# A change to a kernel

A Trainium2 kernel in raw Bass. Each change is traced through the code before it is run; then its result is given, and at the end why.

## The inputs

From the reference program:

~~~python
kernel_name = 'mk_seq_preln_d1_jaxref_r4_629980'
_drawn_inputs = setup_inputs
def setup_inputs(seed: int=0):
    np.random.seed(seed)
    _w = jnp.asarray
    def _L0_attn_setup():
        import jax, jax.numpy as jnp
        import numpy as np
        HID = 512
        HEADS = 16
        HD = HID // HEADS
        EPS = 1e-06
        def _heads(x, b, s):
            return x.reshape(b, s, HEADS, HD).transpose(0, 2, 1, 3)
        key = jax.random.key(seed)
        ks = jax.random.split(key, 9)
        s = 1.0 / np.sqrt(HID)
        return {'hidden_states': jax.random.normal(ks[0], (4, 1024, HID), jnp.float32), 'q_w': jax.random.normal(ks[1], (HID, HID), jnp.float32) * s, 'q_b': jnp.zeros((HID,), jnp.float32), 'k_w': jax.random.normal(ks[2], (HID, HID), jnp.float32) * s, 'k_b': jnp.zeros((HID,), jnp.float32), 'v_w': jax.random.normal(ks[3], (HID, HID), jnp.float32) * s, 'v_b': jnp.zeros((HID,), jnp.float32), 'o_w': jax.random.normal(ks[4], (HID, HID), jnp.float32) * s, 'o_b': jnp.zeros((HID,), jnp.float32)}
    _L0_attn_in = _L0_attn_setup()
    def _L0_ffn_setup():
        import math
        import jax, jax.numpy as jnp
        import numpy as np
        NUM_EXPERTS = 8
        TOP_K = 2
        CAP_FACTOR = 1.25
        D_MODEL = 512
        D_HIDDEN = 2048
        B, S = (4, 512)
        key = jax.random.key(seed)
        ks = jax.random.split(key, 6)
        x = jax.random.normal(ks[0], (B, S, D_MODEL), dtype=jnp.float32)
        gating_w = jax.random.normal(ks[1], (D_MODEL, NUM_EXPERTS), dtype=jnp.float32) * (1.0 / math.sqrt(D_MODEL))
        w1 = jax.random.normal(ks[2], (NUM_EXPERTS, D_MODEL, D_HIDDEN), dtype=jnp.float32) * (1.0 / math.sqrt(D_MODEL))
        b1 = jnp.zeros((NUM_EXPERTS, D_HIDDEN), dtype=jnp.float32)
        w2 = jax.random.normal(ks[3], (NUM_EXPERTS, D_HIDDEN, D_MODEL), dtype=jnp.float32) * (1.0 / math.sqrt(D_HIDDEN))
        b2 = jnp.zeros((NUM_EXPERTS, D_MODEL), dtype=jnp.float32)
        return {'x': x, 'gating_w': gating_w, 'w1': w1, 'b1': b1, 'w2': w2, 'b2': b2}
    _L0_ffn_in = _L0_ffn_setup()
    _d = {'L0_attn_hidden_states': _L0_attn_in['hidden_states'], 'L0_attn_q_w': _L0_attn_in['q_w'], 'L0_attn_q_b': _L0_attn_in['q_b'], 'L0_attn_k_w': _L0_attn_in['k_w'], 'L0_attn_k_b': _L0_attn_in['k_b'], 'L0_attn_v_w': _L0_attn_in['v_w'], 'L0_attn_v_b': _L0_attn_in['v_b'], 'L0_attn_o_w': _L0_attn_in['o_w'], 'L0_attn_o_b': _L0_attn_in['o_b'], 'L0_ffn_gating_w': _L0_ffn_in['gating_w'], 'L0_ffn_w1': _L0_ffn_in['w1'], 'L0_ffn_b1': _L0_ffn_in['b1'], 'L0_ffn_w2': _L0_ffn_in['w2'], 'L0_ffn_b2': _L0_ffn_in['b2']}
    _x0 = _d['L0_attn_hidden_states']
    _d['L0_attn_hidden_states'] = jax.random.normal(jax.random.fold_in(jax.random.key(seed), 1), (4, 1024, 512), dtype=_x0.dtype)
    del _x0
    return _d
def setup_inputs(seed=0):
    import zlib
    import numpy as np
    out = dict(_drawn_inputs(seed))
    spreads = {'L0_attn_q_b': (0.0, 0.685),
     'L0_attn_k_b': (0.0, 0.8),
     'L0_attn_v_b': (0.0, 0.1),
     'L0_attn_o_b': (0.0, 0.1),
     'L0_ffn_b1': (0.0, 0.1),
     'L0_ffn_b2': (0.0, 0.1)}
    factors = {'L0_attn_q_w': 3.376}
    for name, (base, spread) in spreads.items():
        noise = np.random.default_rng([zlib.crc32(name.encode()), seed]).standard_normal(out[name].shape)
        drawn = base * np.exp(spread * noise) if base else spread * noise
        out[name] = jnp.asarray(drawn.astype(out[name].dtype))
    for name, factor in factors.items():
        out[name] = (out[name] * factor).astype(out[name].dtype)
    return out
~~~

## The kernel

This version passes the check below. Parts that the changes do not touch are left out, as marked.

~~~python
from contextlib import ExitStack
import concourse.bass as bass
from concourse import mybir
F32 = mybir.dt.float32
F32R = mybir.dt.float32r
I32 = mybir.dt.int32
ALU = mybir.AluOpType
ACT = mybir.ActivationFunctionType
AX = mybir.AxisListType
P = 128
HEAD_DIM = 32
LN_EPS = 1e-5
# ... lines 13 to 16 left out
PAD = 1024
PAD_SLOTS = 512
def moe_block(nc, x_in, wq_t, bq, wk_t, bk, wv_t, bv, wo_t, bo, gate_w, w1, b1, w2, b2, out):
    B, S, D = x_in.shape
    E, _, HID = w1.shape
    T = B * S
    NT = S // P
    NTILES = B * NT
    KC = D // P
    G = KC
    HPG = P // HEAD_DIM
    CAP = T * TOP_K * CAPACITY_NUM // (E * CAPACITY_DEN)
    STRIDE = CAP + P
    SLOTS = E * STRIDE
    BT = 4
    TT = BT * P
    MC = HID // P
    PAIRS = MC // 2
    HB = S // 512
    R = NT * E
    TPE = 3
    XRING = 4
    RRING = 3
    QUADS = 4
# ... lines 41 to 44 left out
    normed = nc.dram_tensor("normed", [T + PAD, D], F32).ap()
    normed_t = normed[0:T, :].rearrange("(b t p) d -> b t p d", b=B, p=P)
    normed_quads = normed.rearrange("t (b r) -> (t b) r", b=QUADS)
    QUAD = P // QUADS
    x_quads = nc.dram_tensor("x_quads", [NTILES, QUADS * P * P], F32).ap()
    a_quads = nc.dram_tensor("a_quads", [NTILES, QUADS * P * P], F32).ap()
    table = nc.dram_tensor("slot_table", [SLOTS + PAD_SLOTS, 2], F32).ap()
    ctx = ExitStack()
    with ctx:
        def sb(name, shape, dt=F32, scope=ctx):
            return scope.enter_context(nc.sbuf_tensor(name, shape, dt))
        def sem(name):
            return ctx.enter_context(nc.semaphore(name))
# ... lines 58 to 62 left out
        ident = sb("ident", [P, P])
        plan_f = sb("plan_f", [P, 10, E + 1])
        half_i = sb("half_i", [P, E], I32)
        early = sb("early", [P, 1])
        plan = sb("plan", [P, E], I32)
        FOURS, EXTRA, BEFORE, PACKED, COUNT, THREES, WHOLE, FIRST, ALL, SHORT = range(10)
        rows_f = sb("rows_f", [P, 4, E, TPE])
        jgrid = sb("jgrid", [P, E, TPE])
        rows = sb("rows", [P, E + 1, TPE, 2], I32)
        grid_i = sb("grid_i", [P, 2, E, TPE], I32)
        b1_all = sb("b1_all", [P, E, MC])
        b1_cur = sb("b1_cur", [P, MC])
        b2_cur = sb("b2_cur", [P, D])
# ... lines 76 to 85 stand in the diff
        DE = D + E
        whi["k"], wlo["k"] = sa("wk_hi", [P, KC, D], F32R), sa("wk_lo", [P, KC, D], F32R)
        whi["v"], wlo["v"] = sa("wv_hi", [P, KC, DE], F32R), sa("wv_lo", [P, KC, DE], F32R)
        xt_hi = sa("xt_hi", [P, KC, S], F32R)
        xt_lo = sa("xt_lo", [P, KC, S], F32R)
        whi["q"], wlo["q"] = sa("wq_hi", [P, KC, D], F32R), sa("wq_lo", [P, KC, D], F32R)
        xn = sa("xn", [P, 2, D])
# ... lines 93 to 105 left out
        with ExitStack() as before_attention:
            stage = sb("stage", [P, 2, 2048], F32, before_attention)
# ... lines 108 to 142 left out
        tabinit_i = sa("tabinit_i", [P, SLOTS // P], I32)
        tabinit = sa("tabinit", [P, SLOTS // P, 2])
        padinit_i = sa("padinit_i", [P, PAD_SLOTS // P], I32)
        padinit = sa("padinit", [P, PAD_SLOTS // P, 2])
        tok_id = sa("tok_id", [P, T // P], I32)
        ei = sa("ei", [P, E], I32)
# ... lines 149 to 157 left out
        base = sa("base", [P, E, NT + 1])
        m = sa("m", [P, 11, NT])
        slot_i = sa("slot_i", [P, 2, 2, NT], I32)
        rec = sa("rec", [P, 2, 2, NT, 2])
        RM, RS, G1, G2, I1, I2, VA, VB, SA, SB, WS = range(11)
        n_ = sem
# ... lines 164 to 204 left out
        ids_done = n_("ids_done")
# ... lines 206 to 263 left out
        def quad_tokens(row):
            return row.rearrange("p (q i) -> p q i", i=QUAD)
        def turned_rows(k):
            return xq[:].rearrange("p h (a k i) -> p k (h a) i", a=QUADS, k=KC)[:, k]
        def chunk(row, k):
            return row.rearrange("p (i k) -> p k i", k=KC)[:, k]
# ... lines 270 to 273 left out
        def carry(eng):
            eng.sem_inc(carrier, 1)
        def tiles_of(eng, e):
            n = eng.value_load(plan[0:1, slice(e, e + 1) if isinstance(e, int) else bass.ds(e, 1)],
                               min_val=0, max_val=1024 * (TPE * E + 1) + 1023)
            return (n >> 4) & 3, (n >> 2) & 3, n & 3, n >> 10
        def threes_of(eng, e):
            n = eng.value_load(plan[0:1, bass.ds(e, 1)], min_val=0, max_val=1024 * (TPE * E + 1) + 1023)
# ... lines 282 to 284 left out
        def alloc_b():
            names = {}
            def b(name, shape, dt=F32):
                names[name] = sb(name, shape, dt, pb)
            def raw(name, shape):
                with ExitStack() as over:
                    names[name] = sb(name, shape, F32, over)
# ... lines 292 to 296 left out
            b("xg", [P, BT, D])
# ... lines 298 to 300 left out
            raw("w2_raw", [P, MC, D])
            b("w2_lo", [P, MC, D], F32R)
            b("w2_hi", [P, MC, D], F32R)
            b("ys", [P, BT, D])
            b("xq", [P, BT, D])
# ... lines 306 to 309 left out
        w1_raw, w2_raw = nb["w1_raw"], nb["w2_raw"]
        xg, et_hi, et_lo, h32, h_hi, h_lo = (nb[k] for k in ("xg", "et_hi", "et_lo", "h32", "h_hi", "h_lo"))
        ys, xq = nb["ys"], nb["xq"]
        w1_landed = [n_(f"w1_landed{j}") for j in range(PAIRS)]
        w2_landed = [n_(f"w2_landed{j}") for j in range(PAIRS)]
        w1_split_hi, w1_ready = n_("w1_split_hi"), n_("w1_ready")
        w2_split_hi, w2_ready = n_("w2_split_hi"), n_("w2_ready")
# ... lines 317 to 324 stand in the diff
        et_full, et_split_hi, et_ready = n_("et_full"), n_("et_split_hi"), n_("et_ready")
        h_full, h32_done, h_split_hi, h_ready = n_("h_full"), n_("h32_done"), n_("h_split_hi"), n_("h_ready")
        mm2_done, y_full = n_("mm2_done"), n_("y_full")
        y_set, y_done = n_("y_set"), n_("y_done")
        ctx.enter_context(pb)
        h_bank = bank[1:3]
        et_bank = bank[3:5]
        y_bank = [bank[i] for i in (0, 5, 6, 7)]
        LAG = 2
        TRIMMED = 14
        TURN_AT = {12 + h: h for h in range(BT)}
# ... lines 336 to 338 left out
        Y_AT = {10 + h: h for h in range(BT)}
# ... lines 340 to 342 left out
        def _(sp):
# ... lines 344 to 353 left out
            def send_x(v):
                sp.wait_ge(xn_done, v + 1)
                sp.dma_start(x_quads[v].rearrange("(b p r) -> p b r", b=QUADS, p=P),
                             xn[:, v % 2, :].rearrange("p (b r) -> p b r", b=QUADS)).then_inc(x_sent, 16)
# ... lines 358 to 360 left out
            def send_a(v):
                sp.wait_ge(at_done, v + 1)
                sp.dma_start(a_quads[v].rearrange("(b p r) -> p b r", b=QUADS, p=P),
                             at[:, v % 2, :].rearrange("p (b r) -> p b r", b=QUADS)).then_inc(a_sent, 16)
# ... lines 365 to 383 left out
            def store_pads():
                sp.wait_ge(dconst_done, 3)
                zeros = zrow[:].unsqueeze(1).to_broadcast([P, PAD // P, D])
                sp.dma_start(normed[T:T + PAD, :].rearrange("(r p) d -> p r d", p=P), zeros).then_inc(zrow_stored, 16)
                sp.dma_start(out[T:T + PAD, :].rearrange("(r p) d -> p r d", p=P), zeros).then_inc(zrow_stored, 16)
                sp.dma_start(table[0:SLOTS, :].rearrange("(p s) c -> p s c", p=P), tabinit[:]).then_inc(tab_stored, 16)
                sp.dma_start(table[SLOTS:SLOTS + PAD_SLOTS, :].rearrange("(p s) c -> p s c", p=P), padinit[:]) \
# ... lines 391 to 401 left out
            with nc.allow_non_contiguous_dma(reason="512 biases"):
# ... lines 403 to 406 left out
            def load_w1(e, j):
                w1v = w1[e] if isinstance(e, int) else w1[bass.ds(e, 1)].rearrange("a d h -> (a d) h")
                sp.dma_start(w1_raw[:, :, 256 * j:256 * (j + 1)],
                             w1v[:, 256 * j:256 * (j + 1)].rearrange("(p c) h -> p c h", c=KC)) \
                    .then_inc(w1_landed[j], 16)
            def load_w2(e, j):
                w2v = w2[e] if isinstance(e, int) else w2[bass.ds(e, 1)].rearrange("a h d -> (a h) d")
                sp.dma_start(w2_raw[:, 2 * j:2 * j + 2, :],
                             w2v[256 * j:256 * (j + 1), :].rearrange("(c p) d -> p c d", p=P)) \
                    .then_inc(w2_landed[j], 16)
            def load_b2(e):
                b2v = b2[e:e + 1, :] if isinstance(e, int) else b2[bass.ds(e, 1), :]
                sp.dma_start(b2_cur[:], b2v.rearrange("a d -> (a d)").partition_broadcast(P)).then_inc(b2_landed, 16)
            for t in range(1, STEPS):
# ... lines 421 to 424 left out
                if t == 4:
                    load_matrix(3, wo_t)
                    with nc.allow_non_contiguous_dma(reason="biases laid out by partition"):
# ... lines 428 to 445 left out
                if t in EARLY_LOADS:
                    load_w1(0, EARLY_LOADS[t])
                if t == EARLY_W2:
                    sp.wait_ge(num_full, NTILES - NT)
                    load_w2(0, 0)
                    load_b2(0)
            sp.wait_ge(num_full, NTILES)
            load_w2(0, 1)
            store_normed(NTILES - 2)
            store_normed(NTILES - 1)
            load_w1(0, 4)
            load_w2(0, 2)
            load_w1(0, 5)
            load_w2(0, 3)
            load_w1(0, 6)
            load_w2(0, 4)
            load_w1(0, 7)
# ... lines 463 to 483 stand in the diff
            nc.gpsimd.memset(headmask[:], 1.0).then_inc(const_set, 1)
            nc.gpsimd.memset(upper[:], 1.0).then_inc(const_set, 1)
            nc.gpsimd.memset(nhalf[:], -0.5).then_inc(const_set, 1)
            nc.gpsimd.iota(tabinit_i[:], [[1, SLOTS // P]], base=0, channel_multiplier=SLOTS // P).then_inc(ids_done, 1)
            nc.gpsimd.iota(tok_id[:], [[P, T // P]], base=0, channel_multiplier=1).then_inc(ids_done, 1)
            nc.gpsimd.iota(ei[:], [[1, E]], base=0, channel_multiplier=0).then_inc(ids_done, 1)
# ... lines 490 to 496 stand in the diff
            nc.gpsimd.affine_select(out=ident[:], in_=ident[:], compare_op=ALU.not_equal, fill=1.0, base=0,
                                    pattern=[[-1, P]], channel_multiplier=1).then_inc(const_done, 1)
            nc.gpsimd.affine_select(out=headmask[:], in_=headmask[:], compare_op=ALU.is_ge, fill=0.0, base=0,
                                    pattern=[[-HEAD_DIM, HPG], [0, HEAD_DIM]], channel_multiplier=1).then_inc(mask_cut, 1)
            nc.gpsimd.affine_select(out=upper[:], in_=upper[:], compare_op=ALU.is_ge, fill=0.0, base=-1,
                                    pattern=[[1, P]], channel_multiplier=-1).then_inc(const_done, 1)
            pool.wait_ge(mask_cut, 1)
            nc.gpsimd.affine_select(out=headmask[:], in_=headmask[:], compare_op=ALU.is_ge, fill=0.0,
                                    base=HEAD_DIM - 1, pattern=[[HEAD_DIM, HPG], [0, HEAD_DIM]],
                                    channel_multiplier=-1).then_inc(const_done, 1)
# ... lines 507 to 510 left out
                nc.gpsimd.tensor_tensor(out_, tmp_, nhalf[:], ALU.pow).then_inc(ready, 1)
                pool.wait_ge(ready, v + 1)
            def load_table(e, t):
                at_ = (slice(e, e + 1) if isinstance(e, int) else bass.ds(e, 1),
                       slice(t, t + 1) if isinstance(t, int) else bass.ds(t, 1))
                first = pool.value_load(rows[0:1, at_[0], at_[1], 0], min_val=0, max_val=SLOTS + PAD_SLOTS - 3 * P)
                last = pool.value_load(rows[0:1, at_[0], at_[1], 1], min_val=0, max_val=SLOTS + PAD_SLOTS - P)
                carry(pool)
# ... lines 519 to 535 stand in the diff
                for h in range(BT):
                    nc.gpsimd.indirect_dma_start(
                        out=xg[:, h, :], out_offset=None, in_=normed,
# ... lines 539 to 557 stand in the diff
                pool.wait_ge(tabs_copied, 1)
            def hold_table(g):
                pool.wait_ge(tabg_landed, 32 * (g + 1))
                carry(pool)
                nc.gpsimd.tensor_copy(tab_m[:], tab_g[:]).then_inc(tabm_copied, 1)
                pool.wait_ge(tabm_copied, g)
                carry(pool)
            def keep_table(g):
                for h in range(BT):
                    pool.wait_ge(added[h], 16 * g)
                carry(pool)
                nc.gpsimd.tensor_copy(tab_s[:], tab_m[:]).then_inc(tabs_copied, 1)
                pool.wait_ge(tabs_copied, g + 1)
                carry(pool)
            def add_previous(g):
                for i, h in enumerate(Y_ORDER):
                    pool.wait_ge(y_done, BT * g + i + 1)
                    carry(pool)
                    nc.gpsimd.indirect_dma_start(
                        out=out, out_offset=bass.IndirectOffsetOnAxis(ap=tab_s[:, h, 0:1].bitcast(I32), axis=0),
                        in_=ys[:, h, :], in_offset=None, compute_op=ALU.add, bounds_check=T - 1, oob_is_err=False,
                    ).then_inc(added[h], 16)
            def scatter(b, part):
                pool.wait_ge(rec_done, b + 1)
                c, first = part // 2, NT // 2 * (part % 2)
                for i in range(first, first + NT // 2):
                    nc.gpsimd.indirect_dma_start(
                        out=table, out_offset=bass.IndirectOffsetOnAxis(ap=slot_i[:, b % 2, c, i:i + 1], axis=0),
                        in_=rec[:, b % 2, c, i, :], in_offset=None, bounds_check=SLOTS - 1, oob_is_err=False,
# ... lines 587 to 591 left out
            def norm_scale_2(v, part):
                one = slice(v, v + 1)
                pool.wait_ge(mv2_done, v + 1)
                nc.gpsimd.tensor_scalar(ve2[:, one], mv2[:, v, 1:2], part, LN_EPS, ALU.mult, ALU.add).then_inc(ve2_done, 1)
# ... lines 596 to 598 left out
                nc.gpsimd.tensor_scalar(shift2[:, one], mv2[:, v, 0:1], rstd2[:, one], -1.0, ALU.mult, ALU.mult) \
                    .then_inc(shift2_done, 1)
            def mean_2(v):
                pool.wait_ge(x1_done, v + 1)
                nc.gpsimd.tensor_scalar(mv2[:, v, 0:1], sum2[:, v:v + 1], 1.0 / D, None, ALU.mult).then_inc(mean2_done, 1)
            for t in range(STEPS):
# ... lines 605 to 618 left out
                if v is not None:
                    one = slice(v, v + 1)
                    norm_scale(v, mv_done, mv[:, v, 1:2], ve[:, one], rstd[:, one], ve_done, rstd_done)
                    nc.gpsimd.tensor_tensor(std[:, one], ve[:, one], rstd[:, one], ALU.mult).then_inc(std_done, 1)
# ... lines 623 to 631 left out
                if t == EARLY_TABLE:
                    nc.gpsimd.dma_start(tab_g[:], table[0:TT, :].rearrange("(h p) c -> p h c", p=P)).then_inc(tabg_landed, 32)
                if t == EARLY_TABLE + 2:
# ... lines 635 to 637 left out
                    pool.wait_ge(tabg_landed, 32)
                if t in EARLY_GATHERS:
                    for h in EARLY_GATHERS[t]:
                        nc.gpsimd.indirect_dma_start(
                            out=xg[:, h, :], out_offset=None, in_=normed[0:EARLY_BATCHES * S, :],
                            in_offset=bass.IndirectOffsetOnAxis(ap=tab_g[:, h, 0:1].bitcast(I32), axis=0),
# ... lines 644 to 654 left out
                pool.wait_ge(x1_stored[i], 16 * (NTILES // 2))
            pool.wait_ge(zrow_stored, 32)
            pool.wait_ge(plan_ready, 1)
            load_table(0, 0)
            gather_second()
            hold_table(1)
            pool.wait_ge(gathered_rows, 32 * BT)
            pool.wait_ge(et_full, 2 * KC + 1)
# ... lines 663 to 671 stand in the diff
                    with pool.If(t < extra):
                        tile(before + t, e, t + 1)
                tile(before + extra, e + 1, 0)
            with pool.Fori(0, E) as e:
                expert(e)
# ... lines 677 to 683 stand in the diff
            def matrix_hi(m, half):
                act.wait_ge(st_landed[2 * (m % 2) + half], 16 * (m // 2 + 1))
                nc.scalar.activation(whi[MATRICES[m]][:, 2 * half:2 * half + 2, 0:D], matrix_half(m, half), ACT.Copy) \
                    .then_inc(st_hi, 1)
            act.sem_inc(h32_done, 2)
            def split_hi(src, dst, done):
                nc.scalar.activation(dst, src[:].rearrange("p (c t) -> p c t", c=KC), ACT.Copy).then_inc(done, 1)
# ... lines 691 to 698 left out
            def rows_hi(g, k):
# ... lines 700 to 703 left out
                else:
                    act.wait_ge(et_turned, BT * g)
# ... lines 706 to 711 left out
            def b1_load(e, before):
                src = b1_all[:, e, :] if isinstance(e, int) else b1_all[:, bass.ds(e, 1), :].rearrange("p a c -> p (a c)")
                act.wait_ge(h32_done, MC * before + 2)
                carry(act)
                nc.scalar.activation(b1_cur[:], src, ACT.Copy).then_inc(b1_copied, 1)
                act.wait_ge(b1_copied, e + 1)
                carry(act)
            def relu(g, mm):
                act.wait_ge(h_full, MC * g + mm + 1)
                act.wait_ge(h_ready, MC * g + mm + 1)
                nc.scalar.activation(h32[:, mm % 2, :], h_bank[mm % 2][:], ACT.Relu, bias=b1_cur[:, mm:mm + 1]) \
                    .then_inc(h32_done, 1)
            def tile(e, g, final, last):
                split = final and not last
                for mm in range(4, MC):
# ... lines 727 to 733 left out
                tile_end(e, g, split, last)
            def tile_end(e, g, split, last):
                if last:
                    return
                act.wait_ge(h_full, MC * (g + 1))
# ... lines 739 to 778 left out
            for t in range(STEPS):
# ... lines 780 to 830 left out
                if t == EARLY_TABLE + 1:
                    act.wait_ge(q_full, N_ATT)
                    act.wait_ge(kvd_done, 2 * B)
                    nc.scalar.activation(xg[:], zrow[:].unsqueeze(1).to_broadcast([P, BT, D]), ACT.Copy).then_inc(xg_cleared, 1)
# ... lines 835 to 884 left out
            for mm in range(2, MC):
# ... lines 886 to 891 left out
            def expert(e, last):
                _, _, extra, before = tiles_of(act, e)
                with act.Fori(0, TPE - 1) as t:
                    with act.If(t < extra):
                        tile(e, before + t, False, False)
                tile(e, before + extra, True, last)
            with act.Fori(0, E - 1) as e:
# ... lines 899 to 901 left out
        def _(dve):
            ve_ = nc.vector
            dve.sem_inc(h_ready, 2)
            dve.sem_inc(et_ready, 1)
            dve.sem_inc(et_turned, BT)
            dve.sem_inc(y_done, BT)
            ve_.memset(ones[:], 1.0).then_inc(ones_set, 1)
            ve_.memset(zrow[:], 0.0).then_inc(dconst_done, 1)
            ve_.memset(padinit[:], 0.0)
            ve_.memset(tabinit[:], 0.0).then_inc(base_zeroed, 1)
            ve_.memset(pair_v[:, 512:V0 + DE], 0.0).then_inc(half_zeroed, 1)
            ve_.memset(pair_o[:, O0:512], 0.0).then_inc(half_zeroed, 1)
            ve_.memset(vx[:, :, :, P:P + 1], 1.0)
            ve_.memset(base[:, :, NT], 0.0).then_inc(base_zeroed, 1)
# ... lines 916 to 934 stand in the diff
                dve.wait_ge(st_hi, 2 * m + half + 1)
                ve_.tensor_tensor(wlo[MATRICES[m]][:, two, 0:D], matrix_half(m, half),
                                  whi[MATRICES[m]][:, two, 0:D].bitcast(F32), ALU.subtract).then_inc(st_lo, 1)
            def split_lo(src, dst, hi, done):
                ve_.tensor_tensor(dst, src[:].rearrange("p (c t) -> p c t", c=KC), hi.bitcast(F32),
                                  ALU.subtract).then_inc(done, 1)
            def w1_lo_part(e, j):
                dve.wait_ge(w1_split_hi, PAIRS * e + j + 1)
                cols = slice(256 * j, 256 * (j + 1))
                ve_.tensor_tensor(w1_lo[:, :, cols], w1_raw[:, :, cols], w1_hi[:, :, cols].bitcast(F32),
                                  ALU.subtract).then_inc(w1_ready, 1)
            def w2_lo_part(e, j):
                dve.wait_ge(w2_split_hi, PAIRS * e + j + 1)
                two = slice(2 * j, 2 * j + 2)
# ... lines 949 to 955 stand in the diff
                dve.wait_ge(et_split_hi, KC * g + k + 1)
                if isinstance(g, int):
                    src = h_bank[k % 2] if g == 0 else et_bank[k % 2]
                    ve_.tensor_tensor(et_lo[:, k, :], src[:], et_hi[:, k, :].bitcast(F32), ALU.subtract) \
                        .then_inc(et_ready, 1)
                else:
                    ve_.tensor_tensor(quad_tokens(et_lo[:, k, :]), turned_rows(k),
                                      quad_tokens(et_hi[:, k, :]).bitcast(F32), ALU.subtract).then_inc(et_ready, 1)
            def y_weighted(g):
                dve.wait_ge(y_set, BT * (g + 1))
                for i, h in enumerate(Y_ORDER):
                    if i < 2:
                        dve.wait_ge(y_full, 2 * g + i + 1)
                    else:
                        dve.wait_ge(mm2_done, MC * (g + 1) + 4)
                    ve_.scalar_tensor_tensor(out=ys[:, h, :], in0=y_bank[h][:], scalar=tab_s[:, h, 1:2], in1=ys[:, h, :],
                                             op0=ALU.mult, op1=ALU.add).then_inc(y_done, 1)
            def hidden(g, mm):
                v = MC * g + mm
                dve.wait_ge(h32_done, v + 3)
                dve.wait_ge(mm2_done, v + 1)
# ... lines 977 to 980 left out
            def tile(e, g, final, last):
                split = final and not last
                for mm in range(4, MC):
# ... lines 984 to 988 left out
                    if mm in TURN_AT and not last:
                        next_turned(g, TURN_AT[mm])
                tile_end(e, g, split, last)
            def tile_end(e, g, split, last):
                if last:
# ... lines 994 to 1013 left out
            def quads_turned(dst, src):
                return ve_.transpose(dst.rearrange("p (k i a) -> p k a i", k=KC, a=QUADS),
                                     src.rearrange("p (a j k) -> p k a j", a=QUADS, k=KC))
            def normalize_x(v):
# ... lines 1018 to 1020 left out
                ve_.tensor_scalar(xn[:, v % 2, :], xb[:, v % XRING, :], mv[:, v, 0:1], rstd[:, v:v + 1],
                                  ALU.subtract, ALU.mult).then_inc(xn_done, 1)
# ... lines 1023 to 1029 left out
            def state(b):
# ... lines 1031 to 1035 left out
                for g in range(G):
                    ve_.scalar_tensor_tensor(out=kvb[:, g, :], in0=bvb[:, P * g:P * (g + 1)], scalar=ks[:, b % 2, g:g + 1],
                                             in1=acc[g // 2][:, g % 2, 0:P], op0=ALU.mult, op1=ALU.add) \
# ... lines 1039 to 1043 left out
                ve_.tensor_tensor(kvd[:, b % 2, :, 0:P], kvb[:], hm.unsqueeze(1).to_broadcast([P, G, P]), ALU.mult) \
                    .then_inc(kvd_done, 1)
                ve_.tensor_tensor(kvd[:, b % 2, :, P:P + HPG], ks[:, b % 2, :].unsqueeze(2).to_broadcast([P, G, HPG]),
                                  headmask[:, :, 0].unsqueeze(1).to_broadcast([P, G, HPG]), ALU.mult) \
                    .then_inc(kvd_done, 1)
            def residual(v):
# ... lines 1050 to 1056 left out
                else:
                    ve_.scalar_tensor_tensor(out=x1[:, v % 2, :], in0=pair_o[:, O0:O0 + D], scalar=1.0,
                                             in1=xr[:, v % RRING, :], op0=ALU.mult, op1=ALU.add,
                                             accum_out=sum2[:, v:v + 1]).then_inc(x1_done, 1)
                dve.wait_ge(std_done, v + 1)
                ve_.scalar_tensor_tensor(out=lgs[:, v, :], in0=lgx[:, v, :], scalar=std[:, v:v + 1],
                                         in1=pair_o[:, O0 + D:O0 + DE], op0=ALU.mult, op1=ALU.add).then_inc(lgs_done, 1)
# ... lines 1064 to 1090 left out
            def attention(v):
                dve.wait_ge(num_full, v + 1)
                sides = ((bank[6][:, 0:(G - 1) * W], slice(0, G - 1)), (z_cols(v), slice(G - 1, G)))
# ... lines 1094 to 1103 left out
                for src, gs in sides:
                    ng = gs.stop - gs.start
                    ins = ve_.tensor_tensor(
                        at[:, v % 2, P * gs.start:P * gs.stop].rearrange("p (g h c) -> p g h c", h=HPG, c=HEAD_DIM),
                        src.rearrange("p (g c) -> p g c", c=W)[:, :, 0:P].rearrange("p g (h c) -> p g h c", h=HPG),
                        zi[:, 1, gs, :].unsqueeze(3).to_broadcast([P, ng, HPG, HEAD_DIM]), ALU.mult)
# ... lines 1110 to 1129 left out
            def route_logits(b):
                step, k = stepper(b, 0)
                tiles = slice(NT * b, NT * (b + 1))
# ... lines 1133 to 1136 left out
                step(ve_.tensor_tensor(lg[:], over(0), wide(dm[:]), ALU.mult))
                step(ve_.tensor_tensor(lg[:], lg[:], over(1), ALU.add))
                step(ve_.tensor_tensor(lg[:], lg[:], lgs[:, tiles, :], ALU.add))
                step(ve_.tensor_tensor(lg[:], lg[:], wide(rstd2[:, tiles]), ALU.mult))
# ... lines 1141 to 1143 left out
            def choose(step, c):
                step(ve_.tensor_reduce(col(G1 + c), gt[:], AX.X, ALU.max))
                step(ve_.tensor_tensor(tmp[:, 0], gt[:], wide(col(G1 + c)), ALU.not_equal))
                step(ve_.scalar_tensor_tensor(out=tmp[:, 0], in0=tmp[:, 0], scalar=float(E), in1=efw, op0=ALU.mult,
                                              op1=ALU.add))
            def route_gates(b):
# ... lines 1150 to 1153 left out
                step(ve_.tensor_tensor(gt[:], gt[:], wide(col(WS)), ALU.mult))
                choose(step, 0)
                assert k[1] == PARTS[1]
            def route_choices(b):
# ... lines 1158 to 1160 left out
                step(ve_.scalar_tensor_tensor(out=gt[:], in0=oh[:, 0], scalar=-2.0, in1=gt[:], op0=ALU.mult,
# ... lines 1162 to 1167 left out
            def route_positions(b):
                step, k = stepper(b, 3)
                step(ve_.tensor_copy(totals[:, :, 0], base[:, :, NT]))
# ... lines 1171 to 1173 left out
                step(ve_.tensor_tensor_scan(base[:].rearrange("p e t -> p (e t)"), keep[:].rearrange("p e t -> p (e t)"),
                                            totals[:].rearrange("p e t -> p (e t)"), 0.0, ALU.mult, ALU.add))
                ve_.tensor_tensor(pos[:].rearrange("p t e -> p e t"),
                                  cum_bank(b)[:, 0:R].rearrange("p (t e) -> p e t", e=E), base[:, :, 0:NT],
# ... lines 1178 to 1183 left out
                if b == EARLY_BATCHES - 1:
                    ve_.tensor_scalar(early[:], base[:, 0, NT:NT + 1], float(TT), None, ALU.min).then_inc(early_done, 1)
                    dve.wait_ge(early_done, 1)
            def route_records(b):
# ... lines 1188 to 1191 left out
                step(ve_.tensor_tensor(tmp[:], pos[:].unsqueeze(1).to_broadcast([P, 2, NT, E]), oh[:], ALU.mult))
                step(ve_.tensor_reduce(both(SA), tmp[:], AX.X, ALU.add))
                step(ve_.tensor_scalar(both(VA), both(SA), float(CAP), float(SLOTS), ALU.is_ge, ALU.mult))
                step(ve_.tensor_tensor(both(SA), both(SA), both(VA), ALU.add))
                step(ve_.scalar_tensor_tensor(out=slot_i[:, b % 2], in0=both(I1), scalar=float(STRIDE), in1=both(SA),
                                              op0=ALU.mult, op1=ALU.add))
                step(ve_.tensor_tensor(rec[:, b % 2, :, :, 1], both(G1),
                                       col(WS).unsqueeze(1).to_broadcast([P, 2, NT]), ALU.mult))
                ids = tok_id[:, b * NT:(b + 1) * NT].unsqueeze(1).to_broadcast([P, 2, NT])
                ve_.tensor_copy(rec[:, b % 2, :, :, 0].bitcast(I32), ids).then_inc(rec_done, 1)
                assert k[1] == PARTS[4], k[1]
            def x_lo(src, v):
                cols = slice(P * (v % NT), P * (v % NT + 1))
# ... lines 1205 to 1209 left out
            for t in range(STEPS):
# ... lines 1211 to 1221 left out
                if t == GATES:
                    dve.wait_ge(small_landed, 80)
                    ve_.tensor_tensor(gw[:, :, E:2 * E], gw[:, :, 0:E], bot[:].unsqueeze(2).to_broadcast([P, KC, E]),
                                      ALU.mult).then_inc(gwb_done, 1)
# ... lines 1226 to 1231 left out
                if t == QUERY - 1:
                    dve.wait_ge(small_landed, 80)
                    ve_.tensor_scalar(bq_neg[:], bqt[:], -1.0, None, ALU.mult).then_inc(bq_ready, 1)
# ... lines 1235 to 1329 left out
            fours, extra, threes = plan_f[:, FOURS, 0:E], plan_f[:, EXTRA, 0:E], plan_f[:, THREES, 0:E]
            planning(ve_.memset(plan_f[:], 0.0))
            planning(ve_.memset(plan_f[:, BEFORE, 0:1], 1.0))
            planning(ve_.tensor_scalar(rows_of, base[:, :, NT], float(CAP), None, ALU.min))
# ... lines 1334 to 1336 left out
            for blocks, test in ((3, ALU.is_gt), (4, ALU.is_le), (6, ALU.is_gt), (7, ALU.is_gt), (8, ALU.is_le),
                                 (8, ALU.is_le), (9, ALU.is_gt)):
                planning(ve_.scalar_tensor_tensor(out=fours, in0=rows_of, scalar=float(blocks * P), in1=fours,
                                                  op0=test, op1=ALU.add))
            for blocks in (4, 8):
                planning(ve_.scalar_tensor_tensor(out=extra, in0=rows_of, scalar=float(blocks * P), in1=extra,
# ... lines 1343 to 1346 left out
            planning(ve_.scalar_tensor_tensor(out=threes, in0=extra, scalar=1.0, in1=fours, op0=ALU.add,
                                              op1=ALU.subtract))
            whole, first, all_, short = (plan_f[:, c, 0:E] for c in (WHOLE, FIRST, ALL, SHORT))
            planning(ve_.tensor_scalar(half_i[:], rows_of, float(P - 1), None, ALU.add))
            planning(ve_.tensor_scalar(half_i[:], half_i[:], 6, 1, ALU.logical_shift_right, ALU.bitwise_and))
# ... lines 1352 to 1354 left out
            planning(ve_.tensor_tensor(first, threes, whole, ALU.subtract))
            planning(ve_.scalar_tensor_tensor(out=short, in0=whole, scalar=float(-TPE), in1=first, op0=ALU.add,
                                              op1=ALU.mult))
            planning(ve_.tensor_scalar(short, short, float(TPE), None, ALU.add))
            planning(ve_.tensor_scalar(first, fours, float(TT), None, ALU.mult))
            planning(ve_.scalar_tensor_tensor(out=all_, in0=threes, scalar=float(3 * P), in1=first, op0=ALU.mult,
                                              op1=ALU.add))
            packed = plan_f[:, PACKED, 0:E]
            planning(ve_.tensor_scalar(packed, plan_f[:, BEFORE, 0:E], 1024.0, 4.0, ALU.mult, ALU.add))
            planning(ve_.scalar_tensor_tensor(out=packed, in0=whole, scalar=64.0, in1=packed, op0=ALU.mult, op1=ALU.add))
            planning(ve_.scalar_tensor_tensor(out=packed, in0=short, scalar=256.0, in1=packed, op0=ALU.mult, op1=ALU.add))
            planning(ve_.scalar_tensor_tensor(out=packed, in0=extra, scalar=5.0, in1=packed, op0=ALU.mult, op1=ALU.add))
            planning(ve_.scalar_tensor_tensor(out=packed, in0=fours, scalar=12.0, in1=packed, op0=ALU.mult, op1=ALU.add))
            wide_threes = threes.unsqueeze(2).to_broadcast([P, E, TPE])
            planning(ve_.tensor_tensor(rows_f[:, 1], jgrid[:], wide_threes, ALU.subtract))
            planning(ve_.tensor_scalar(rows_f[:, 1], rows_f[:, 1], 0.0, None, ALU.max))
            planning(ve_.scalar_tensor_tensor(out=rows_f[:, 0], in0=rows_f[:, 1], scalar=float(P), in1=rows_f[:, 0],
                                              op0=ALU.mult, op1=ALU.add))
            planning(ve_.tensor_tensor(rows_f[:, 2], jgrid[:], wide_threes, ALU.is_ge))
            planning(ve_.tensor_tensor(rows_f[:, 0], rows_f[:, 0], first.unsqueeze(2).to_broadcast([P, E, TPE]), ALU.add))
            planning(ve_.tensor_tensor(rows_f[:, 1], rows_f[:, 2], all_.unsqueeze(2).to_broadcast([P, E, TPE]), ALU.mult))
            planning(ve_.tensor_tensor(rows_f[:, 0], rows_f[:, 0], rows_f[:, 1], ALU.subtract))
            planning(ve_.scalar_tensor_tensor(out=rows_f[:, 3], in0=rows_f[:, 0], scalar=float(-SLOTS), in1=rows_f[:, 2],
                                              op0=ALU.add, op1=ALU.mult))
            planning(ve_.tensor_scalar(rows_f[:, 3], rows_f[:, 3], float(SLOTS + 3 * P), None, ALU.add))
# ... lines 1380 to 1383 left out
            for mm in range(6, MC):
# ... lines 1385 to 1387 left out
            def expert(e, last):
                _, _, extra_, before = tiles_of(dve, e)
                with dve.Fori(0, TPE - 1) as t:
                    with dve.If(t < extra_):
                        tile(e, before + t, False, False)
                tile(e, before + extra_, True, last)
            with dve.Fori(0, E - 1) as e:
# ... lines 1395 to 1397 left out
        def _(pe):
            mm_ = nc.tensor.matmul
            pe.sem_inc(mm2_done, 4)
            pe.sem_inc(et_full, 1)
            def warm(times, cols=P):
                for _ in range(times):
# ... lines 1404 to 1408 left out
            def product(out_, left, right, n, first=True, last=True, matrix=None, shared=False, begun=None):
                for c in range(n):
# ... lines 1411 to 1414 left out
                    ins = mm_(out_, lh, rh, start=(first and c == 0), stop=False, skip_group_check=shared)
# ... lines 1416 to 1418 left out
                    ins = mm_(out_, ll, rh, start=False, stop=(last and c == n - 1), skip_group_check=shared)
# ... lines 1420 to 1425 left out
            def second_turned(g, k0):
                if k0 == 0:
                    pe.wait_ge(gathered_rows, 32 * BT)
                pe.wait_ge(et_ready, KC * g + k0 + 1)
                for k in (k0, k0 + 1):
                    for h in range(BT):
                        ins = nc.tensor.transpose(et_bank[k % 2][:, P * h:P * (h + 1)], chunk(xg[:, h, :], k), ident[:])
                    ins.then_inc(et_full, 1)
            def rows_turned_early(k):
                if k == 0:
                    pe.wait_ge(gathered_rows, 16 * BT)
                    pe.wait_ge(qp_done, N_ATT)
                    pe.wait_ge(v_done, NTILES)
                if k >= 2:
                    pe.wait_ge(et_ready, k)
                for h in range(BT):
                    ins = nc.tensor.transpose(h_bank[k % 2][:, P * h:P * (h + 1)], chunk(xg[:, h, :], k), ident[:])
                ins.then_inc(et_full, 1)
            def first_layer(e, g, s, cols_, begun=None):
                if s % 2 == 0:
                    pe.wait_ge(w1_ready, PAIRS * e + s // 2 + 1)
                pe.wait_ge(h32_done, MC * g + s + 1)
                if s == 0:
                    pe.wait_ge(et_ready, KC * g + KC + 1)
                cols = slice(P * s, P * (s + 1))
                product(h_bank[s % 2][:, 0:cols_], lambda k: (w1_hi[:, k, cols], w1_lo[:, k, cols]),
                        lambda k: (et_hi[:, k, 0:cols_], et_lo[:, k, 0:cols_]), KC, begun=begun).then_inc(h_full, 1)
            def hidden_ready(e, g, n):
                if n % 2 == 0:
                    pe.wait_ge(w2_ready, PAIRS * e + n // 2 + 1)
                pe.wait_ge(h_ready, MC * g + n + 3)
                if n == 0 and not (isinstance(g, int) and g == 0):
                    pe.wait_ge(y_done, BT * (g + 1))
            def block_product(n, h):
                toks = slice(P * h, P * (h + 1))
                return product(y_bank[h][:], lambda k: (h_hi[:, n % 4, toks], h_lo[:, n % 4, toks]),
                               lambda k: (w2_hi[:, n, :], w2_lo[:, n, :]), 1, first=(n == 0), last=(n == MC - 1))
            def fourth_block(e, g, n):
                hidden_ready(e, g, n)
                ins = block_product(n, Y_ORDER[0])
                if n == MC - 1:
                    ins.then_inc(y_full, 1)
            def three_blocks(e, g, n):
# ... lines 1469 to 1471 left out
                ins.then_inc(mm2_done, 1)
            def last_pair(e, g):
                n = MC - 2
# ... lines 1475 to 1481 left out
                mid.then_inc(mm2_done, 1)
                ins.then_inc(mm2_done, 1)
            def second_layer(e, g, n):
                fourth_block(e, g, n)
                if n < MC - 2:
                    three_blocks(e, g, n)
                elif n == MC - 1:
                    last_pair(e, g)
            def tile(e, g, t, threes, whole, short):
                for s in range(MC + LAG):
                    with pe.If(t >= threes):
                        if s < MC:
                            first_layer(e, g, s, TT)
                        if s >= LAG:
                            fourth_block(e, g, s - LAG)
# ... lines 1497 to 1558 left out
            for t in range(STEPS):
# ... lines 1560 to 1636 left out
                if v is not None:
# ... lines 1638 to 1645 left out
                    for g in range(G):
                        first = KV0[g // 2] + (P + 1) * (g % 2)
# ... lines 1648 to 1680 left out
            with nc.Fori(0, E, engines=[pe.engine], head_slot={pe.engine: 0}) as e:
                _, threes, extra, before = tiles_of(pe, e)
# ... lines 1683 to 1708 left out
~~~

## The check

Each version is built for the chip and then run in the instruction-level simulator with its race detector on. The run must end, and the outputs must be finite and agree with the reference within bounds. A version can fail by a data race, a semaphore race, a deadlock, NaN or inf, wrong values, a read of memory that it has not written, or a refusal by the build. The simulator fills memory that was never written with NaN and refuses most reads of bytes that still belong to an earlier tile.

## Change 1, to the kernel above

~~~diff
--- before.py
+++ after.py
@@ -76,10 +76,6 @@
         tab_g = sb("tab_g", [P, BT, 2])
         tab_m = sb("tab_m", [P, BT, 2])
         tab_s = sb("tab_s", [P, BT, 2])
-        tab_q = sb("tab_q", [P, BT * QUADS])
-        quad_rows = sb("quad_rows", [P, BT * QUADS], I32)
-        quad_i = sb("quad_i", [P, 2], I32)
-        quad_f = sb("quad_f", [P, 1])
         pa = ExitStack()
         sa = lambda name, shape, dt=F32: sb(name, shape, dt, pa)
         whi, wlo = {}, {}
@@ -317,8 +313,9 @@
         b1_landed, b1_copied = n_("b1_landed"), n_("b1_copied")
         b2_landed = n_("b2_landed")
         tabg_landed, tabs_copied = n_("tabg_landed"), n_("tabs_copied")
-        tabq_landed, tabm_copied, quads_done = n_("tabq_landed"), n_("tabm_copied"), n_("quads_done")
+        tabm_copied = n_("tabm_copied")
         et_turned = n_("et_turned")
+        spread_done = n_("spread_done")
         gathered_rows = n_("gathered_rows")
         gathered = [n_(f"gathered{i}") for i in range(BT)]
         added = [n_(f"added{i}") for i in range(BT)]
@@ -463,21 +460,43 @@
             for j in range(5, PAIRS):
                 load_w2(0, j)
             sp.wait_ge(plan_ready, 1)
+            def spread(g):
+                for h in range(BT):
+                    sp.wait_ge(gathered[h], 16 * g)
+                carry(sp)
+                sp.wait_ge(et_turned, BT * g)
+                carry(sp)
+                for a in range(QUADS):
+                    for b in range(QUADS):
+                        sp.dma_start(xg[QUAD * b:QUAD * (b + 1), :, P * a:P * (a + 1)],
+                                     xq[QUAD * a:QUAD * (a + 1), :, P * b:P * (b + 1)]).then_inc(spread_done, 16)
+            def next_weights(e, g, s):
+                if s < MC:
+                    sp.wait_ge(h_full, MC * g + s + 1)
+                    carry(sp)
+                    load_w1(e + 1, s // 2)
+                if s > LAG:
+                    sp.wait_ge(mm2_done, MC * g + s - LAG + 1 + 4)
+                    carry(sp)
+                    load_w2(e + 1, s // 2 - 1)
             with sp.Fori(0, E - 1) as e:
                 _, _, extra, before = tiles_of(sp, e)
+                with sp.Fori(0, TPE - 1) as t:
+                    with sp.If(t < extra):
+                        spread(before + t)
                 g = before + extra
-                for s in range(1, MC + LAG, 2):
-                    if s < MC:
-                        sp.wait_ge(h_full, MC * g + s + 1)
-                        carry(sp)
-                        load_w1(e + 1, s // 2)
-                    if s > LAG:
-                        sp.wait_ge(mm2_done, MC * g + s - LAG + 1 + 4)
-                        carry(sp)
-                        load_w2(e + 1, s // 2 - 1)
+                next_weights(e, g, 1)
+                next_weights(e, g, 3)
+                spread(g)
+                for s in range(5, MC + LAG, 2):
+                    next_weights(e, g, s)
                 sp.wait_ge(y_set, BT * (g + 1))
                 carry(sp)
                 load_b2(e + 1)
+            _, _, extra, before = tiles_of(sp, E - 1)
+            with sp.Fori(0, TPE - 1) as t:
+                with sp.If(t < extra):
+                    spread(before + t)
         @block.gpsimd
         def _(pool):
             nc.gpsimd.memset(ident[:], 0.0).then_inc(const_set, 1)
@@ -490,7 +509,6 @@
             nc.gpsimd.iota(padinit_i[:], [[1, PAD_SLOTS // P]], base=0, channel_multiplier=PAD_SLOTS // P).then_inc(ids_done, 1)
             nc.gpsimd.iota(grid_i[:, 0], [[0, E], [1, TPE]], base=0, channel_multiplier=0).then_inc(ids_done, 1)
             nc.gpsimd.iota(grid_i[:, 1], [[STRIDE, E], [3 * P, TPE]], base=0, channel_multiplier=0).then_inc(ids_done, 1)
-            nc.gpsimd.iota(quad_i[:, 0:1], [[0, 1]], base=0, channel_multiplier=1).then_inc(ids_done, 1)
             nc.gpsimd.memset(rows[:, E, :, 0:1], SLOTS).then_inc(const_set, 1)
             nc.gpsimd.memset(rows[:, E, :, 1:2], SLOTS + 3 * P).then_inc(const_set, 1)
             pool.wait_ge(const_set, 6)
@@ -519,17 +537,6 @@
                 nc.gpsimd.dma_start(tab_g[:, 0:3, :], table[bass.ds(first, 3 * P), :].rearrange("(h p) c -> p h c", p=P)) \
                     .then_inc(tabg_landed, 16)
                 nc.gpsimd.dma_start(tab_g[:, 3, :], table[bass.ds(last, P), :]).then_inc(tabg_landed, 16)
-                with nc.allow_non_contiguous_dma(reason="row numbers, by quadrant"):
-                    for b in range(QUADS):
-                        quad = slice(QUAD * b, QUAD * (b + 1))
-                        nc.gpsimd.dma_start(
-                            tab_q[quad, 0:3 * QUADS],
-                            table[bass.ds(first, 3 * P), 0:1].rearrange("(q i) c -> i (q c)", i=QUAD)) \
-                            .then_inc(tabq_landed, 16)
-                        nc.gpsimd.dma_start(
-                            tab_q[quad, 3 * QUADS:4 * QUADS],
-                            table[bass.ds(last, P), 0:1].rearrange("(q i) c -> i (q c)", i=QUAD)) \
-                            .then_inc(tabq_landed, 16)
             def gather_second():
                 pool.wait_ge(tabg_landed, 64)
                 pool.wait_ge(et_full, KC + 1)
@@ -539,19 +546,13 @@
                         in_offset=bass.IndirectOffsetOnAxis(ap=tab_g[:, h, 0:1].bitcast(I32), axis=0),
                     ).then_inc(gathered_rows, 16)
             def gather_next(g):
-                pool.wait_ge(tabq_landed, 128 * (g + 1))
-                pool.wait_ge(et_turned, BT * g)
-                carry(pool)
-                nc.gpsimd.tensor_scalar(quad_rows[:], tab_q[:].bitcast(I32), float(QUADS), quad_f[:], ALU.mult, ALU.add) \
-                    .then_inc(quads_done, 1)
-                pool.wait_ge(quads_done, g)
+                pool.wait_ge(et_ready, KC * g + KC + 1)
                 carry(pool)
                 for h in range(BT):
-                    for a in range(QUADS):
-                        nc.gpsimd.indirect_dma_start(
-                            out=xg[:, h, P * a:P * (a + 1)], out_offset=None, in_=normed_quads,
-                            in_offset=bass.IndirectOffsetOnAxis(ap=quad_rows[:, QUADS * h + a:QUADS * h + a + 1], axis=0),
-                        ).then_inc(gathered[h], 16)
+                    nc.gpsimd.indirect_dma_start(
+                        out=xq[:, h, :], out_offset=None, in_=normed,
+                        in_offset=bass.IndirectOffsetOnAxis(ap=tab_m[:, h, 0:1].bitcast(I32), axis=0),
+                    ).then_inc(gathered[h], 16)
             def keep_first():
                 pool.wait_ge(gathered_rows, 16 * BT)
                 nc.gpsimd.tensor_copy(tab_s[:], tab_g[:]).then_inc(tabs_copied, 1)
@@ -663,9 +664,11 @@
             def tile(g, e, t):
                 load_table(e, t)
                 add_previous(g)
+                keep_table(g)
+                pool.wait_ge(et_turned, BT * g)
+                carry(pool)
+                hold_table(g + 1)
                 gather_next(g)
-                keep_table(g)
-                hold_table(g + 1)
             def expert(e):
                 _, _, extra, before = tiles_of(pool, e)
                 with pool.Fori(0, TPE - 1) as t:
@@ -677,7 +680,7 @@
             _, _, extra, before = tiles_of(pool, E - 1)
             add_previous(before + extra + 1)
             for h in range(BT):
-                pool.wait_ge(gathered[h], 64 * (before + extra))
+                pool.wait_ge(gathered[h], 16 * (before + extra))
                 pool.wait_ge(added[h], 16 * (before + extra + 1))
         @block.scalar
         def _(act):
@@ -916,19 +919,15 @@
             ve_.memset(keep[:, :, 1:NT + 1], 1.0).then_inc(base_zeroed, 1)
             ve_.memset(keep[:, :, 0], 0.0).then_inc(base_zeroed, 1)
             dve.wait_ge(base_zeroed, 4)
-            dve.wait_ge(ids_done, 7)
+            dve.wait_ge(ids_done, 6)
             ve_.tensor_scalar(tabinit[:, :, 0].bitcast(I32), tabinit_i[:], PAD_SLOTS - 1, T, ALU.bitwise_and,
                               ALU.bitwise_or).then_inc(dconst_done, 1)
             ve_.tensor_scalar(padinit[:, :, 0].bitcast(I32), padinit_i[:], PAD_SLOTS - 1, T + PAD_SLOTS,
                               ALU.bitwise_and, ALU.bitwise_or).then_inc(dconst_done, 1)
             ve_.tensor_copy(jgrid[:], grid_i[:, 0])
             ve_.tensor_copy(rows_f[:, 0], grid_i[:, 1])
-            ve_.tensor_scalar(quad_i[:, 1:2], quad_i[:, 0:1], 5, 3, ALU.logical_shift_right, ALU.bitwise_and) \
-                .then_inc(ids_done, 1)
-            dve.wait_ge(ids_done, 8)
-            ve_.tensor_copy(quad_f[:], quad_i[:, 1:2])
             ve_.tensor_copy(ef[:], ei[:]).then_inc(ids_done, 1)
-            dve.wait_ge(ids_done, 9)
+            dve.wait_ge(ids_done, 7)
             dve.wait_ge(const_done, 3)
             def matrix_lo(m, half):
                 two = slice(2 * half, 2 * half + 2)
@@ -949,7 +948,7 @@
                 ve_.tensor_tensor(w2_lo[:, two, :], w2_raw[:, two, :], w2_hi[:, two, :].bitcast(F32),
                                   ALU.subtract).then_inc(w2_ready, 1)
             def next_turned(g, h):
-                dve.wait_ge(gathered[h], 64 * g)
+                dve.wait_ge(spread_done, 16 * QUADS * QUADS * g)
                 ve_.transpose(xq[:, h, :].rearrange("p (a k i) -> p a k i", a=QUADS, k=KC),
                               xg[:, h, :].rearrange("p (a i k) -> p a k i", a=QUADS, k=KC)).then_inc(et_turned, 1)
             def rows_lo(g, k):
~~~

### Trace

**Step 1. The hunks.**
- Buffers: `tab_q`, `quad_rows`, `quad_i`, `quad_f` are removed.
- Semaphores: `tabq_landed`, `quads_done` are removed; `spread_done` is added.
- SP: adds `spread(g)`, sixteen SBUF-to-SBUF DMAs `xq` to `xg`. It is called per extra tile, between `next_weights(e, g, 3)` and s=5, and in a tail for expert E-1.
- Pool constants: one iota on `ids_done` is removed.
- `load_table`: the `tab_q` loads are removed.
- `gather_next`: now waits `et_ready`, and gathers whole rows into `xq` by `tab_m`.
- Pool `tile`: order is now add, keep, wait `et_turned`, hold, gather.
- Pool end: `gathered` wait is 16 per tile instead of 64.
- DVE: `ids_done` waits become 6 and 7; the `quad_i`/`quad_f` work goes; `next_turned` waits `spread_done`.

**Step 2. Does the new route give the same data?** Formerly partition 32b+i of `xg[:, h, 128a:]` received `normed_quads` row 4·row+b, where row is table entry 32a+i of block h. That is columns 128b..128b+127 of that token. Now `xq[p, h, :]` is the row of entry p, and `xg[QUAD*b.., :, P*a..]` takes `xq[QUAD*a.., :, P*b..]`. Partition 32b+i, column 128a+c receives token 32a+i, column 128b+c, so the two layouts agree. Both DMA sides are [32, 4, 128] with the partition in dim 0, as the Trainium skill's SBUF page requires, and the last dim is contiguous.

**Step 3. Which table does the gather use?** `hold_table(1)` puts tile 1's records in `tab_m` at `tabg_landed` 64 (early load 32, then `load_table(0, 0)`). Pool `tile(1)`: `load_table` brings 96; `add_previous(1)` uses `tab_s` of tile 0; `keep_table(1)` copies tile 1's `tab_m` to `tab_s`; `hold_table(2)` waits 32·3=96 and copies tile 2's records; `gather_next(1)` then fetches tile 2. The keep stands before the hold, so tile 1's record is not lost. `tabm_copied` is 1 after the first hold and 2 after the second, matching waits 1 and 2, so the gather's offsets are written before it is issued.

**Step 4. Can a hold overwrite `tab_m` under an unfinished gather?** Before `hold_table(g + 1)` stands `pool.wait_ge(et_turned, BT * g)`. `et_turned` starts at 4 and gains 4 per tile, one from each `next_turned` call. For g=1 it is already met and no gather has used `tab_m`. For g=2 it needs 8: all of `next_turned(1)`, which waits `spread_done` 256, and `spread(1)` waits every `gathered[h]` at 16. Gather 1 has therefore completed. The same chain holds for a middle g=10 (40) and the last. `tab_g` is safe too: the hold waits for its own copy before the next `load_table`, and ahead of `tile(1)` Pool has also waited `gathered_rows` 32·BT for `gather_second`, which reads `tab_g`.

**Step 5. Is `xq` free when the gather writes it?** Its readers are `rows_hi(g, k)` and `rows_lo(g, k)` through `turned_rows`. `et_ready` starts at 1 and gains KC=4 per tile; `KC * g + KC + 1` is 9 for g=1 and 13 for g=2, meaning all four low parts of tile g are done, and each waited `et_split_hi`. So both readers are finished. At g=1 the value 9 comes after the early tiles, whose DVE, ACT and PE work precedes it in their streams; Pool has also waited `x1_stored`. How `pb` lies over `pa` is in lines left out.

**Step 6. Is `xg` free when `spread(g)` writes it?** For g≥2 the reader is `next_turned(g-1)`; `sp.wait_ge(et_turned, BT * g)` covers all four. For g=1 that wait is met at once, so the other wait must carry the order: `gathered` 16 comes from a gather issued after `et_ready` 9, hence after `second_turned`'s PE transposes of `xg` were consumed, and Pool had waited `gathered_rows` 32·BT. Ordered.

**Step 7. Does `next_turned` write `xq` while a spread reads it?** `spread_done` collects 16 DMAs × 16 = 256 per tile, and the wait is `16 * QUADS * QUADS * g`. The DMA page warns about two in-flight DMAs filling one semaphore: here the wait needs the full total. Spread g+1 cannot add early, since it waits `et_turned` BT·(g+1), which follows all waits of `next_turned(g)`. Likewise `gathered[h]` gains 16 only for one gather in flight, because gather g+1 waits on `et_ready` of tile g+1.

**Step 8. Can SP's order deadlock?** For the last tile g of expert e, SP waits `h_full` 16g+2 and 16g+4 (if MC=16) and `mm2_done` 16g+6, all early in tile g, before DVE reaches mm=12 in `TURN_AT`. Then `spread(g)` waits Pool's gather, which needs `y_done` of tile g-1, its additions, and `et_ready` of tile g. Might DVE be blocked on a weight load queued behind the spread before doing `y_weighted(g-1)`? `hidden(g, 4)` waits `mm2_done` 16g+5, the first block of tile g, whose `hidden_ready` waits `y_done` BT·(g+1). DVE must thus have issued `y_weighted(g-1)` before reaching tile g's body, so no cycle forms there. SP's trailing waits (s=17 needs `mm2_done` 16(g+1)+4, then `y_set`) are met by the end of tile g; the data of spread g+1 is first read at mm 12 of tile g+1. The exact place of the weight splits is in lines left out.

**Step 9. Do the tile sets match?** DVE calls `next_turned` for all tiles from 1 except the last. SP spreads before..before+extra for experts 0..E-2, and only t<extra for expert E-1: the same set. Pool also gathers for the last tile, from the pad rows at `rows[:, E]`; that goes to `xq` with no reader, after `et_ready` of the last tile, and the end waits `gathered` 16·last, equal to the number of gathers.

**Step 10. Constants.** Pool's iotas are tabinit, tok_id, ei, padinit and two grids: 6. DVE waits 6, then the `ef` copy makes 7. A waiter on `ids_done` in lines left out cannot be checked. No printed line names a removed buffer; `normed_quads` is merely unused.

**Step 11. Does moving `keep_table` earlier disturb `tab_s`?** Its readers for tile g-1 are the weighting (`y_done` waited in `add_previous`), the setting before it (`y_set`), and the scatter-adds, waited by `added[h]` 16·g. All are finished.

**Step 12. Weighing.** No fault was found. The riskiest new access is the gather into `xq`, closed by `pool.wait_ge(et_ready, KC * g + KC + 1)`; the next is `tab_m`'s reuse, closed by the `et_turned` wait before the hold. Residual risk lies in unseen lines: the SBUF overlay, remaining `ids_done` waits and SP registers. The forecast is a pass.

Verdict before the run: it passes the check (chance of passing: 82 in 100).

### Result

The version passed the check. It also gave the right result on a Trainium2 chip.

## Why change 1 passed

A near version failed with a data race:

~~~text
RaceCondition: Single-core race (core 0)
WRITE(tab_g) without proper synchronization with prior op READ(tab_g) that updates gathered0 to 16, but this WRITE only waited on gathered0 >= 0. The current op is SDMA packets on SWDGE queue 0 (qPoolDynamic) engines 0,1,2,3,4,5,6,7,8,9,10,11,12,13,14,15 (#85 on engine 0).
Prior Instruction I-1718 :  PL DMACopy out=[dt.float32@xq_set:[[2048, 128], [1, 512]]] in=[dt.float32@normed_set:[[512, 5120], [1, 512]], dt.int32@tab_g_set:[[8, 128], [1, 1]], R[Pool_last_index_1716]] queue=qPoolDynamic mode=Copy oob_is_err=True cce_op=AluOpType.bypass single_packet=False ant_dge_precooked=False  update:S[gathered0]+=16
[cut]
~~~

From that version to this one:

~~~diff
--- before.py
+++ after.py
@@ -547,5 +547,4 @@
                     ).then_inc(gathered_rows, 16)
             def gather_next(g):
-                pool.wait_ge(tabg_landed, 32 * (g + 2))
                 pool.wait_ge(et_ready, KC * g + KC + 1)
                 carry(pool)
@@ -553,5 +552,5 @@
                     nc.gpsimd.indirect_dma_start(
                         out=xq[:, h, :], out_offset=None, in_=normed,
-                        in_offset=bass.IndirectOffsetOnAxis(ap=tab_g[:, h, 0:1].bitcast(I32), axis=0),
+                        in_offset=bass.IndirectOffsetOnAxis(ap=tab_m[:, h, 0:1].bitcast(I32), axis=0),
                     ).then_inc(gathered[h], 16)
             def keep_first():
@@ -666,7 +665,9 @@
                 load_table(e, t)
                 add_previous(g)
+                keep_table(g)
+                pool.wait_ge(et_turned, BT * g)
+                carry(pool)
+                hold_table(g + 1)
                 gather_next(g)
-                keep_table(g)
-                hold_table(g + 1)
             def expert(e):
                 _, _, extra, before = tiles_of(pool, e)
~~~

A gather reads its row offsets from a table. That table must not be rewritten until the gather is known complete, here through a wait for its completion increment. The message reports a breach of this rule, and the Trainium skill's DMA page says the same queue or engine is no substitute for waiting on the first DMA's semaphore.

The near version broke it. Its `gather_next` took offsets from `tab_g`, and the next tile's `load_table` writes `tab_g` again. No line in between waited on `gathered`. The message names that pair: gather I-1718 into `xq`, which brings `gathered0` to 16, and a `tab_g` write that "only waited on gathered0 >= 0".

This version takes offsets from `tab_m`. So in `tile` only the copy in `hold_table` reads `tab_g`, and `pool.wait_ge(tabm_copied, g)` there has seen that copy finish before the next tile's `load_table` overwrites `tab_g`.

The hazard moves to `tab_m`, which `hold_table(g + 1)` rewrites. There `pool.wait_ge(et_turned, BT * g)` stands first. For g=2 it needs 8: 4 from the start and 4 from `next_turned(1)`. That call waits `spread_done` 256, and `spread(1)` issues its DMAs only after every `gathered[h]` has reached 16. The first gather has therefore finished. For g=1 no gather has read `tab_m`.

`keep_table(g)` still stands ahead of the hold, as it did in the near version, and saves tile g's records in `tab_s` before `tab_m` is replaced; both now come before the gather, which needs the new `tab_m`.

The trace in hindsight. The forecast was right. Step 4 decided it: it asked whether the hold could overwrite the table under an unfinished gather, and followed `et_turned`, `spread_done` and `gathered` to the close. It also covered `tab_g`, the buffer of the near version's race. Step 3 gave the matching order of keep, hold and gather. Steps 5, 8 and 10 rested partly on left-out lines (the overlay of the two scopes and most of `rows_hi`, the place of the weight splits, other waits on `ids_done`); the pass settles these doubts for the simulator, and the chip gave the right result. Step 12 ranked the `xq` write above the reuse of `tab_m`, although the near version failed over table reuse.

To carry over. When a change makes an indirect DMA take its offsets from another buffer, find the next write of that buffer and the wait before it that implies the gather's own completion semaphore, directly or through another engine's chain.
